# Graph network stack: linear layers, GAT, multi-head flow attention with fallback

A Trainium2 kernel in Tile, and a series of changes to it. Each change is traced through the code, then its result is given.

`fast_form` keeps the graphs' features in SBUF, runs the early layers in one pool scope, then walks a list of Heads and Out units with `flow_period(k)`, where `unit(lag)` picks the unit that is `lag` periods old. For each unit, TensorE makes scores into PSUM, and `maxima` on VectorE stores the negated masked scores in `p` with each row's minimum. Those minima go through DRAM into `topb`, `shift` subtracts them, and `exps` on ScalarE applies `AF.Exp`. `join` adds odd blocks to even ones so that `values` can use differences of value blocks, `normalize` scales the result, and `back`, `back_pool` and `store` finish an Out unit. Tile derives the waits for the data that instructions share from the traced reads and writes, and the `bufs` of each SBUF or PSUM tag bound how many of its tiles are open at once.

## The inputs

The reference program's inputs, by name, type and shape:

~~~text
x: float32 [32, 512, 64]
adj: float32 [512, 512]
L0_gnn_weight_self: float32 [64, 64]
L0_gnn_weight_neighbor: float32 [64, 64]
L0_gnn_bias: float32 [64]
L1_gnn_net_params: float32 [8192]
L2_gnn_W: float32 [64, 64]
L2_gnn_a: float32 [128]
L3_gnn_Wh: float32 [8, 64, 128]
L3_gnn_bh: float32 [8, 128]
L3_gnn_W_out: float32 [1024, 64]
L3_gnn_b_out: float32 [64]
~~~

## The kernel

This version passes the check below. Parts that the changes do not touch are left out, as marked.

~~~python
from contextlib import ExitStack
import concourse.bass as bass
import concourse.tile as tile
from concourse import mybir
from concourse.masks import make_identity
from concourse._compat import with_exitstack
F32 = mybir.dt.float32
AF = mybir.ActivationFunctionType
OP = mybir.AluOpType
AX = mybir.AxisListType
PSUM = bass.MemoryType.PSUM
P = 128
LN_EPS = 1e-5
GAT_NEG = -9000000000000000.0
FLOW_NEG = -1e16
BIG = 3.0e38
@with_exitstack
def fast_form(
    ctx: ExitStack,
    tc: tile.TileContext,
    x: bass.AP,
    adj: bass.AP,
# ... lines 23 to 34 left out
):
    nc = tc.nc
    B, N, F = x.shape
    C = N // P
    H, _, D = w_heads.shape
    G = min(8, B)
    NG = B // G
    F2 = 2 * F
    Q = P // 32
    const = ctx.enter_context(tc.tile_pool(name="const", bufs=1))
    xpool = ctx.enter_context(tc.tile_pool(name="xpool", bufs=1))
    tiny = ctx.enter_context(tc.tile_pool(name="tiny", bufs=4))
    ident = const.tile([P, P], F32, name="ident")
    make_identity(nc, ident)
    eps = const.tile([P, 1], F32, name="eps")
    nc.vector.memset(eps, LN_EPS)
    warm = tiny.tile([P, 1], F32, name="warm")
    nc.scalar.activation(warm, eps, AF.Sqrt)
    early = ctx.enter_context(tc.tile_pool(name="early", bufs=1))
    setup_ctx = ExitStack()
    setup = setup_ctx.enter_context(tc.tile_pool(name="setup", bufs=1))
    adj_p = setup.tile([P, C, C, P], F32, name="adj_p")
    adj_raw = setup.tile([P, C, N], F32, name="adj_raw", tag="raw")
    xs = [xpool.tile([P, G, C, F], F32, name=f"x{g}") for g in range(NG)]
# ... lines 59 to 66 left out
    def load_blockdiag(src, name):
        t = setup.tile([P, F2], F32, name=name)
        nc.vector.memset(t, 0.0)
        for k in range(2):
            nc.gpsimd.dma_start(t[k * F : (k + 1) * F, k * F : (k + 1) * F], src)
        return t
    ws2 = load_blockdiag(w_self, "ws2")
# ... lines 74 to 77 left out
    def load_row(src, name):
        t = setup.tile([P, F], F32, name=name)
        nc.gpsimd.dma_start(
            t, bass.AP(tensor=src.tensor, offset=src.offset, ap=[[0, P], [1, F]])
        )
        return t
    bias0_b = load_row(bias0, "bias0_b")
    a12 = const.tile([P, 2], F32, name="a12")
    b_out2 = const.tile([P, 1], F32, name="b_out2")
    wh_sb = const.tile([P, H, D], F32, name="wh_sb")
    for k in range(2):
        rows = slice(k * F, (k + 1) * F)
        nc.gpsimd.dma_start(a12[rows, :], a_gat.rearrange("(o f) -> f o", f=F))
        nc.gpsimd.dma_start(b_out2[rows, :], b_out.rearrange("(f o) -> f o", o=1))
        nc.sync.dma_start(wh_sb[rows], w_heads.rearrange("h f d -> f h d"))
    for k in range(4, G, 2):
# ... lines 94 to 96 left out
    wo_sb = const.tile([P, H, F], F32, name="wo_sb")
    nc.sync.dma_start(wo_sb, w_out.rearrange("(h d) f -> d h f", d=D))
    bh_raw = setup.tile([H, D], F32, name="bh_raw")
    nc.gpsimd.dma_start(bh_raw, b_heads)
    wgv = setup.tile([P, F + 1], F32, name="wgv")
    bh = const.tile([P, H], F32, name="bh")
    m2 = const.tile([P, H, F], F32, name="m2")
    bh01 = const.tile([P, H], F32, name="bh01")
    wa1 = setup.tile([P, P], F32, name="wa1")
    adj_t_ctx = ExitStack()
    adj_t_pool = adj_t_ctx.enter_context(tc.tile_pool(name="adjt", bufs=1))
    adj_t = adj_t_pool.tile([P, C, N], F32, name="adj_t")
    adj_f = adj_p.rearrange("p c k q -> p c (k q)")
    flow_neg = const.tile([P, C, N], F32, name="flow_neg")
    BC = B * C
    least = const.tile([P, BC + 1], F32, name="least")
    sound = const.tile([P, 2 + 2 * C], F32, name="sound")
    unsound = const.tile([1, 1], F32, name="unsound")
    least_out = const.tile([P, B // 2], F32, name="least_out")
    E_MAX = 5.0
    def masks():
        nc.vector.tensor_scalar(flow_neg, adj_f, 0.0, FLOW_NEG, op0=OP.is_equal, op1=OP.mult)
    root_d = const.tile([P, C], F32, name="root_d")
    urow = const.tile([P, N], F32, name="urow")
    def scales():
        own = tiny.tile([P, C], F32, name="own_edge")
# ... lines 123 to 130 left out
        root = tiny.tile([P, C], F32, name="root")
# ... lines 132 to 146 left out
    def judge_rows(c):
# ... lines 148 to 152 left out
        )
        nc.vector.tensor_tensor(t, t, adj_f[:, c], OP.subtract)
        nc.vector.scalar_tensor_tensor(t, t, -1.0, t, op0=OP.mult, op1=OP.max)
        nc.vector.scalar_tensor_tensor(
# ... lines 157 to 164 left out
    def halves(k):
        return slice(k * F, (k + 1) * F)
    def row_pair(name):
        return pairs_of[0].tile([P, 2, N], F32, name=name, tag="row")
    acc_of, pairs_of = [], []
    def acc(name, shape):
        return acc_of[0].tile(shape, F32, name=name, tag=acc_of[1])
    def judge():
        own = tiny.tile([P, 1], F32, name="own")
# ... lines 174 to 183 left out
    def transpose_adj(ps):
        for k in range(C):
            pt = ps.tile([P, N], F32, name="pt", tag="ps")
# ... lines 187 to 189 left out
    def gat_weights():
# ... lines 191 to 196 left out
        wa = setup.tile([P, 2], F32, name="wa")
# ... lines 198 to 200 left out
        size = tiny.tile([P, 2], F32, name="size")
# ... lines 202 to 208 left out
    def flow_weights():
        whT = pairs_of[0].tile([P, H, 2, F], F32, name="whT", tag="row")
# ... lines 211 to 233 left out
    def pair_transpose(ps_pool, sb_tile, h, tag, evac, ps_tag="ps"):
        pt = ps_pool.tile([P, N], F32, name=f"{tag}_ps", tag=ps_tag)
# ... lines 236 to 240 left out
    LATE = 7
    ROOM = 6
    tops = [const.tile([P, 32], F32, name=f"top{i}") for i in range(2)]
    for t in tops:
        nc.gpsimd.memset(t, 0.0)
    ones = const.tile([P, 32], F32, name="ones32")
    nc.gpsimd.memset(ones, 1.0)
    class Pair:
        def begin(self):
# ... lines 250 to 252 left out
        def features(self, step):
            pass
        def make_hx(self):
            pass
        def make_g(self):
            pass
        def make_gs(self):
            pass
        def judge_product(self):
            pass
        def make_v(self):
            pass
        def y_pe(self):
            pass
        def y_act(self):
            pass
        def y_dve(self):
            pass
        def back(self):
            pass
        def back_dve(self):
            pass
        def back_pool(self):
            pass
        def store(self):
            pass
        def scores(self, r):
            g, x = self.terms()
            ps = ps_s.tile([P, 2, N], F32, name="s_ps", tag="s")
            self.s_ps[r] = ps
            for k in range(2):
                nc.tensor.matmul(
                    ps[:, k], lhsT=g[halves(k), r * P : (r + 1) * P], rhs=x[halves(k), :],
                    start=True, stop=True,
                )
        def maxima(self, r):
            if r == 0:
                self.begin()
            ps = self.s_ps.pop(r)
            self.p[r] = pbuf.tile([P, 2, N], F32, name="p_att")
            for k in range(2):
                at = k * C + r
                nc.vector.tensor_tensor_reduce(
                    out=self.p[r][:, k], in0=ps[:, k], in1=flow_neg[:, r], scale=-1.0,
                    scalar=BIG, op0=OP.add, op1=OP.min, accum_out=self.top[:, at : at + 1],
                )
        def spread_out(self):
            t = tiny.tile([P, 32], F32, name="top_t")
            nc.vector.transpose(t, self.top)
            self.top_row = dram.tile([2 * C, P], F32, name="top_row")
            for q in range(Q):
                nc.sync.dma_start(
                    self.top_row[:, q * 32 : (q + 1) * 32], t[q * 32 : q * 32 + 2 * C, :]
                )
        def spread_in(self):
            self.topb = wk.tile([P, 2, N], F32, name="topb")
            nc.sync.dma_start(
                self.topb.rearrange("p k n -> p (k n)"),
                self.top_row.rearrange("(o r) p -> o (r p)", o=1).to_broadcast([P, 2 * N]),
            )
        def shift(self, r):
            nc.gpsimd.tensor_tensor(self.p[r], self.p[r], self.topb, OP.subtract)
        def exps(self, r):
            to = self.p[r]
            if r % 2:
                to = self.joined = ps_s.tile([P, 2, N], F32, name="e_ps", tag="s")
            nc.scalar.activation(to, self.p[r], AF.Exp, scale=-1.0)
        def join(self, r):
            nc.vector.tensor_tensor(self.p[r], self.joined, self.p[r - 1], OP.add)
        def values(self, j):
            if j == 0:
                self.av = ps_v.tile([P, N], F32, name="av")
            for k in range(2):
                nc.tensor.matmul(
                    self.av[halves(k), :],
                    lhsT=self.v(k, j) if j % 2 else self.less_next(k, j),
                    rhs=self.p[j][:, k],
                    start=(j == 0), stop=(j == C - 1),
                )
        def totals(self):
            ps = ps_m.tile([P, N], F32, name="tot_ps", tag="m")
            for e in range(2):
                for k in range(2):
                    q = (2 * k + e) * 32
                    nc.tensor.matmul(
                        ps[q : q + 32, :], lhsT=ones, rhs=self.p[2 * e + 1][:, k],
                        start=True, stop=True,
                    )
            self.tot = wk.tile([P, N], F32, name="tot", bufs=1)
            self.parts = tiny.tile([P, 2, 8], F32, name="parts")
            nc.scalar.copy(self.tot, ps)
        def totals_out(self, e, queue):
            rows = self.tot.rearrange("(k e r) n -> k e r n", k=2, e=2)
            queue.dma_start(
                self.parts[:, e], rows[:, e, 0].rearrange("k (g i) -> k g i", i=8)
            )
        def recips(self):
            self.rec = tiny.tile([P, 8], F32, name="rec_flow")
            nc.vector.tensor_reduce(
                self.rec, self.parts.rearrange("p e i -> p i e"), AX.X, OP.add
            )
            nc.vector.reciprocal(self.rec, self.rec)
        def recips_out(self):
            self.rec_row = dram.tile([2, N], F32, name="rec_row")
            nc.sync.dma_start(
                self.rec_row.rearrange("k (g i) -> (k g) i", i=8), self.rec
            )
        def recips_in(self):
            self.recb = wk.tile([P, N], F32, name="recb")
            for k in range(2):
                nc.sync.dma_start(
                    self.recb[halves(k), :], self.rec_row[k : k + 1, :].to_broadcast([F, N])
                )
        def normalize(self):
            self.o = wk.tile([P, N], F32, name="o_att")
            nc.vector.tensor_tensor(self.o, self.av, self.recb, OP.mult)
    class Heads(Pair):
# ... lines 370 to 374 left out
        def __init__(self, b, i):
            self.b, self.i = b, i
            self.s_ps = {}
        def features(self, step):
            b = self.b
            if self.i:
                return
            mean, rstd = (t[:, b % 2] for t in flow_stats[b // 2])
            if step == 0:
                less = tiny.tile([P, C], F32, name="less")
                nc.scalar.mul(less, mean, -1.0)
                h = Heads.hn[b] = early.tile([P, C, F], F32, name="hn3", bufs=5)
                for c in range(C):
                    nc.scalar.activation(
                        h[:, c], xs[b // G][:, b % G, c], AF.Relu, bias=less[:, c : c + 1],
                        scale=1.0,
                    )
            elif step == 1:
                h = Heads.hn[b]
                for c in range(C):
                    nc.scalar.mul(h[:, c], h[:, c], rstd[:, c : c + 1])
            elif step == 2:
                h = Heads.hn[b]
                hs = Heads.hs[b] = early.tile([P, C, 2, F], F32, name="hs3", bufs=2)
                for c in range(C):
                    nc.scalar.mul(
                        hs[:, c], h[:, c, None].to_broadcast([P, 2, F]), root_d[:, c : c + 1]
                    )
                d = Heads.hd[b] = early.tile([P, C // 2, F], F32, name="hd3", bufs=5)
                nc.gpsimd.tensor_tensor(d, h[:, 0::2], h[:, 1::2], OP.subtract)
            else:
                nc.vector.tensor_reduce(
                    least[:, b * C : (b + 1) * C], Heads.hn[b], AX.X, OP.max
                )
        def make_hx(self):
            if self.i == 0:
                Heads.hx[self.b] = pair_transpose(
                    acc_of[0], lambda n: early.tile([P, N], F32, name=n, bufs=4),
                    Heads.hs.pop(self.b), "hx", nc.scalar.copy, acc_of[1],
                )
        def make_g(self):
# ... lines 416 to 432 left out
            for k in range(2):
                u = self.pair[k]
                u.g = early.tile([P, N], F32, name="g", bufs=3)
                nc.scalar.copy(u.g, pss[k])
        def y_pe(self):
            self.y = []
            for k in range(2):
                ps = ps_m.tile([P, N], F32, name="y_ps", tag="m")
                nc.tensor.matmul(
                    ps, lhsT=wh_sb[halves(k), 2 * self.i + k, :], rhs=self.o[halves(k), :],
                    start=True, stop=True,
                )
                self.y.append(ps)
        def y_act(self):
            self.cat = row_pair("cat")
            for k in range(2):
                h = 2 * self.i + k
                nc.scalar.activation(
                    self.cat[:, k], self.y[k], AF.Identity, bias=bh01[:, h : h + 1], scale=0.01
                )
                Heads.cat[self.b, h] = self.cat[:, k]
        def y_dve(self):
            for k in range(2):
                h = 2 * self.i + k
                nc.vector.scalar_tensor_tensor(
                    self.cat[:, k], self.y[k], bh[:, h : h + 1], self.cat[:, k],
                    op0=OP.add, op1=OP.max,
                )
        def terms(self):
            return self.g, self.x
        def v(self, k, j):
            return self.hnv[:, j, :]
        def less_next(self, k, j):
            return self.hdv[:, j // 2]
    class Out(Pair):
        def __init__(self, b):
            self.b = b
            self.s_ps = {}
        def product(self, h):
            if h == 0:
                self.gps = ps_g.tile([P, N], F32, name="gT_ps")
# ... lines 474 to 479 left out
        def keep_product(self):
            self.gT = wk.tile([P, N], F32, name="gT", bufs=LATE + 1)
            nc.scalar.copy(self.gT, self.gps)
        def make_v(self):
            ps = ps_m.tile([P, C, P], F32, name="gV_ps", tag="m")
            for c in range(C):
                nc.tensor.transpose(ps[:, c], self.gT[:, c * P : (c + 1) * P], ident)
            self.gV = wk.tile([P, C, P], F32, name="gV", bufs=1)
            nc.scalar.copy(self.gV, ps)
            self.gD = wk.tile([P, C // 2, P], F32, name="gD", bufs=1)
            nc.vector.tensor_tensor(
                self.gD, ps[:, 0::2], self.gV[:, 1::2], OP.subtract
            )
        def make_gs(self):
            self.gs = wk.tile([P, N], F32, name="gs")
            nc.gpsimd.tensor_tensor(self.gs, self.gT, urow, OP.mult)
        def judge_product(self):
            nc.vector.tensor_reduce(
                least_out[:, self.b // 2 : self.b // 2 + 1], self.gT, AX.X, OP.min,
                apply_absolute_value=True,
            )
        def terms(self):
            return self.gs, self.gs
        def v(self, k, j):
            return self.gV[:, j, halves(k)]
        def less_next(self, k, j):
            return self.gD[:, j // 2, halves(k)]
        def y_act(self):
            nc.scalar.activation(self.o, self.o, AF.Identity, bias=b_out2, scale=1.0)
        def back(self):
            self.ps = ps_m.tile([P, C, 2, F], F32, name="back_ps", tag="m")
            for c in range(C):
                nc.tensor.transpose(self.ps[:, c], self.o[:, c * P : (c + 1) * P], ident)
            y = row_pair("y")
            self.y, self.w = (
                y[:, k].rearrange("p (c k f) -> p c k f", k=2, c=C) for k in range(2)
            )
            nc.scalar.activation(self.w, self.ps, AF.Copy, bias=-1.0, scale=0.01)
        def back_dve(self):
            nc.vector.scalar_tensor_tensor(
                self.y, self.ps, -1.0, self.w, op0=OP.add, op1=OP.max
            )
        def back_pool(self):
            for k in range(2):
                nc.gpsimd.tensor_tensor(
                    self.y[:, :, k], self.y[:, :, k],
                    xs[self.b // G][:, self.b % G + k], OP.add,
                )
        def store(self):
            for k in range(2):
                nc.sync.dma_start(
                    out[self.b + k].rearrange("(p c) f -> p c f", c=C), self.y[:, :, k]
                )
    def any_zero():
        def across(src, rows, name):
            ps = ps_m.tile([P, P], F32, name=name, tag="m")
            n = src.shape[0]
            nc.tensor.transpose(ps[:rows, :n], src, ident[:n, :n])
            return ps[:rows, :n]
        own = tiny.tile([P, 1], F32, name="own")
        nc.vector.tensor_reduce(own, least, AX.X, OP.min)
        two = tiny.tile([1, 2], F32, name="two")
        nc.vector.tensor_reduce(two[:, 0:1], across(own, 1, "own_ps"), AX.X, OP.min)
        best = tiny.tile([B // 2, 2], F32, name="best")
        nc.vector.tensor_reduce(
            best,
            across(least_out, B // 2, "out_ps").rearrange("b (k f) -> b k f", k=2),
            AX.X, OP.max,
        )
        worst = tiny.tile([B // 2, 1], F32, name="worst")
        nc.vector.tensor_reduce(worst, best, AX.X, OP.min)
        nc.vector.tensor_reduce(
            two[:, 1:2], across(worst, 1, "worst_ps"), AX.X, OP.min
        )
        flag = tiny.tile([1, 1], F32, name="flag")
        nc.vector.tensor_reduce(flag, two, AX.X, OP.min)
        nc.vector.scalar_tensor_tensor(
            again, flag, 0.0, unsound, op0=OP.is_equal, op1=OP.max
        )
    def planned(units, products):
        class Nothing:
            def __getattr__(self, name):
                return lambda *args: None
        nothing = Nothing()
        def period(t):
            def unit(lag):
                return units[t - lag] if 0 <= t - lag < len(units) else nothing
            now, ahead = unit(0), unit(-1)
            for r in range(2, C):
                now.scores(r)
            unit(3).recips_in()
            unit(1).shift(0)
            unit(1).exps(0)
            unit(2).totals()
            unit(2).totals_out(1, nc.scalar)
            u, h = products.get(t - 1, (None, 0))
            if u and h == H - 1:
                u.keep_product()
            unit(1).shift(2)
            unit(1).exps(2)
            for r in range(2, C):
                now.maxima(r)
            now.spread_out()
            unit(2).totals_out(0, nc.sync)
            now.spread_in()
            for r in range(2):
                ahead.scores(r)
            unit(4).y_pe()
            unit(4).y_act()
            unit(3).normalize()
            for r in range(2):
                ahead.maxima(r)
            unit(4).back()
            unit(4).y_dve()
            unit(4).back_dve()
            unit(1).shift(1)
            unit(1).exps(1)
            for j in range(C):
                unit(2).values(j)
            u, h = products.get(t, (None, 0))
            if u:
                u.product(h)
            unit(2).recips()
            unit(2).recips_out()
            unit(1).join(1)
            unit(1).shift(3)
            unit(1).exps(3)
            unit(5).back_pool()
            unit(-2).make_gs()
            unit(5).store()
            unit(1).join(3)
            unit(-3).features(3)
            unit(-2).judge_product()
            unit(1).make_v()
            unit(-4).make_hx()
            unit(-2).make_g()
            for step in range(3):
                for lag, odd in ((step - 7, 0), (step - 11, 1)):
                    u = unit(lag)
                    if getattr(u, "i", None) == 0 and u.b % 2 == odd:
                        u.features(step)
            if t == len(units):
                any_zero()
        return period
    flow = []
    due = []
    products = {}
    late = []
    for b in range(0, B, 2):
        out_unit = Out(b)
        for i in range(H // 2):
            pair = [Heads(b + k, i) for k in range(2)]
            for k in range(2):
# ... lines 633 to 635 left out
                if k:
                    for e in range(2):
                        products[len(flow) + 3 + e] = out_unit, 2 * i + e
                if due and len(flow) >= due[0][0]:
                    v = due.pop(0)[1]
                    (flow if v.b < B - 2 - 2 * LATE else late).append(v)
        due.append((len(flow) + LATE, out_unit))
    flow += late + [due.pop()[1]]
    assert not due and len(late) == LATE
    flow_period = planned(flow, products)
    flow_stats = [None] * (B // 2)
    with (
        tc.tile_pool(name="pairs_a", bufs=H + 3) as pairs,
        tc.tile_pool(name="ln_a", bufs=3) as lnp,
        tc.tile_pool(name="h_a", bufs=6) as hap,
        tc.tile_pool(name="work_a", bufs=2) as work,
        tc.tile_pool(name="ps_a", bufs=4, space=PSUM) as ps_t,
        tc.tile_pool(name="ps_o", bufs=2, space=PSUM) as ps_o,
        tc.tile_pool(name="ps_g", bufs=2, space=PSUM) as ps_g,
    ):
        M = B // 2
        def pair_of(i):
            b = 2 * i
            return xs[b // G][:, b % G : b % G + 2]
        def centre(to, i):
            x4 = pair_of(i)
            mean = tiny.tile([P, 2, C], F32, name="mean", bufs=B // 2 + 12)
            nc.vector.tensor_reduce(mean, x4, AX.X, OP.add)
            nc.vector.tensor_scalar(mean, mean, 1.0 / F, None, op0=OP.mult)
            nc.vector.tensor_tensor(
                to, x4, mean[:, :, :, None].to_broadcast([P, 2, C, F]), OP.subtract
            )
            return mean
        class Norm:
            def __init__(self, i):
                self.i = i
            def a(self):
                self.h = hap.tile([P, C, 2, F], F32, name="hn")
                self.hv = self.h.rearrange("p c k f -> p k c f")
                centre(self.hv, self.i)
            def square(self):
                self.sq = lnp.tile([P, 2, C, F], F32, name="sq")
                nc.scalar.activation(self.sq, self.hv, AF.Square)
# ... lines 679 to 685 left out
        class Spread:
            def __init__(self):
                self.var = tiny.tile([P, 4, 2, C], F32, name="var")
                self.norms = []
            def add(self, n):
                nc.vector.tensor_reduce(self.var[:, len(self.norms)], n.sq, AX.X, OP.add)
                self.norms.append(n)
            def root(self):
                self.m = len(self.norms)
                if self.m:
                    self.std = tiny.tile([P, 4, 2, C], F32, name="std")
                    nc.scalar.activation(
                        self.std[:, : self.m], self.var[:, : self.m], AF.Sqrt,
                        bias=eps, scale=1.0 / F,
                    )
            def turn(self):
                if self.m:
                    rstd = tiny.tile([P, 4, 2, C], F32, name="rstd", bufs=B // 2 + 9)
# ... lines 704 to 706 left out
        def neighbours(lhs):
            p = ps_t.tile([P, N], F32, name="nt_ps", tag="ps")
# ... lines 709 to 713 left out
        def copied(p, tag):
            t = work.tile([P, N], F32, name=tag, bufs=1 + (tag == "nt1b"))
            nc.scalar.copy(t, p)
            return t
        def flipped(h, tag):
            return pair_transpose(
                ps_t, lambda n: work.tile([P, N], F32, name=n, bufs=1), h, tag,
                nc.scalar.copy,
            )
        def project(terms, tag):
            p = ps_o.tile([P, C, 2, F], F32, name=tag, tag="po")
            for c in range(C):
                for i, (t, w) in enumerate(terms):
                    nc.tensor.matmul(
# ... lines 728 to 730 left out
                        start=(i == 0),
                        stop=(i == len(terms) - 1),
                    )
            return p
        class Gat:
            def __init__(self, i, h):
                self.i, self.h = i, h
            def flip(self):
                self.ht = flipped(self.h, "ht2")
            def prepare(self):
                self.wh_ps = [
                    ps_t.tile([P, C, F + 1], F32, name="wh_ps", tag="ps") for b in range(2)
# ... lines 743 to 750 left out
                e1 = ps_t.tile([P, N], F32, name="e1_ps", tag="ps")
# ... lines 752 to 756 left out
                self.v = work.tile([P, 2 * C, F + 1], F32, name="v")
                self.q = tiny.tile([P, 2 * C], F32, name="q")
# ... lines 759 to 772 left out
            def scores(self, part):
                self.s = getattr(self, "s", []) + [row_pair("s") for b in range(C // 2)]
                for b in range(part * C, (part + 1) * C):
                    nc.vector.scalar_tensor_tensor(
                        self.s[b // 2][:, b % 2], self.c, self.q[:, b : b + 1],
                        mask_t[b // C][:, b % C], op0=OP.max, op1=OP.mult,
                    )
            def values(self, rows=range(C)):
                if 0 in rows:
                    self.acc = [
                        ps_g.tile([P, C, F + 1], F32, name="acc") for k in range(2)
                    ]
                for r in rows:
                    for b in range(2 * C):
                        for k in range(2):
                            nc.tensor.matmul(
                                self.acc[k][:, r],
                                lhsT=self.s[b // 2][halves(k), b % 2, r * P : (r + 1) * P],
                                rhs=self.v[halves(k), b],
                                start=(b == 0), stop=(b == 2 * C - 1),
                            )
            def end(self):
                self.read()
                self.rest()
            def read(self):
                rec = tiny.tile([P, 2, C], F32, name="rec")
                self.sq = o = work.tile([P, 2, C, F], F32, name="o")
# ... lines 800 to 817 left out
        nt1b, z, po0 = {}, {}, {}
        def make(store, i):
            if 0 <= i < M:
                store[i] = Norm(i)
                return store[i]
        acc_of[:] = ps_t, "ps"
        pairs_of[:] = [pairs]
# ... lines 825 to 842 left out
        def middle(nt1):
            po = project([(nt1, wl2[0])], "po1a")
            z = work.tile([P, C, F2], F32, name="z", bufs=1)
            nc.scalar.activation(z, po.rearrange("p c b f -> p c (b f)"), AF.Relu)
            return z
        def slot(k, more):
            l0, l1 = 0 <= k < M, 0 <= k - 2 < M
            if l0:
                x2 = pair_of(k).rearrange("p k c f -> p (k c) f")
                nc.gpsimd.tensor_tensor(
                    x2, x2, bias0_b[:, None, :].to_broadcast([P, 2 * C, F]), OP.add
                )
# ... lines 855 to 923 left out
        def fill(n):
            p = ps_t.tile([P, N], F32, name="fill_ps", tag="ps")
# ... lines 926 to 1003 left out
        mask_t = [
            setup.tile([P, C, N], F32, name=f"mask{b}", tag=("raw", "mask")[b])
# ... lines 1006 to 1039 left out
    pairs_of[:] = [ctx.enter_context(tc.tile_pool(name="pairs_b", bufs=H - 2))]
    pbuf = ctx.enter_context(tc.tile_pool(name="pbuf", bufs=4 * C - 2))
    wk = ctx.enter_context(tc.tile_pool(name="work_b", bufs=2))
    dram = ctx.enter_context(
        tc.tile_pool(name="dram", bufs=4, space=bass.MemoryType.DRAM)
    )
    ps_s = ctx.enter_context(tc.tile_pool(name="ps_s", bufs=2, space=PSUM))
    ps_m = ctx.enter_context(tc.tile_pool(name="ps_m", bufs=2, space=PSUM))
    ps_g = ctx.enter_context(tc.tile_pool(name="ps_g", bufs=1, space=PSUM))
    ps_v = ctx.enter_context(tc.tile_pool(name="ps_v", bufs=1, space=PSUM))
# ... lines 1050 to 1058 left out
    ):
        for k in range(-1, len(flow) + ROOM):
            flow_period(k)
@with_exitstack
# ... lines 1063 to 1078 left out
):
    nc = tc.nc
    B, N, F = x.shape
    C = N // P
    H, _, D = w_heads.shape
    G = min(8, B)
    NG = B // G
    F2 = 2 * F
    const = ctx.enter_context(tc.tile_pool(name="const", bufs=1))
    xpool = ctx.enter_context(tc.tile_pool(name="xpool", bufs=1))
    tiny = ctx.enter_context(tc.tile_pool(name="tiny", bufs=4))
    adj_p = const.tile([P, C, C, P], F32, name="adj_p")
    setup_ctx = ExitStack()
    setup = setup_ctx.enter_context(tc.tile_pool(name="setup", bufs=1))
    adj_raw = setup.tile([P, C, N], F32, name="adj_raw")
    nc.sync.dma_start(adj_raw, adj.rearrange("(p c) m -> p c m", c=C))
    xs = []
    for g in range(NG):
        xg = xpool.tile([P, G, C, F], F32, name=f"x{g}")
# ... lines 1098 to 1100 left out
    def load_blockdiag(src, name):
        t = const.tile([P, F2], F32, name=name)
        nc.vector.memset(t, 0.0)
        for k in range(2):
            nc.gpsimd.dma_start(t[k * F : (k + 1) * F, k * F : (k + 1) * F], src)
        return t
    ws2 = load_blockdiag(w_self, "ws2")
# ... lines 1108 to 1111 left out
    def load_row(src, name):
        t = const.tile([P, F], F32, name=name)
        nc.gpsimd.dma_start(
            t, bass.AP(tensor=src.tensor, offset=src.offset, ap=[[0, P], [1, F]])
        )
# ... lines 1117 to 1119 left out
    a1 = const.tile([P, 2], F32, name="a1")
    nc.vector.memset(a1, 0.0)
    a2 = const.tile([P, 1], F32, name="a2")
    wh_sb = const.tile([P, H, D], F32, name="wh_sb")
    for k in range(2):
        rows = slice(k * F, (k + 1) * F)
        nc.gpsimd.dma_start(a1[rows, k : k + 1], a_gat[0:F].rearrange("(f o) -> f o", o=1))
        nc.gpsimd.dma_start(a2[rows, :], a_gat[F : 2 * F].rearrange("(f o) -> f o", o=1))
        nc.gpsimd.dma_start(wh_sb[rows], w_heads.rearrange("h f d -> f h d"))
    wo_sb = const.tile([P, H, F], F32, name="wo_sb")
    nc.gpsimd.dma_start(wo_sb, w_out.rearrange("(h d) f -> d h f", d=D))
    bh_raw = setup.tile([H, D], F32, name="bh_raw")
    nc.gpsimd.dma_start(bh_raw, b_heads)
    ident = const.tile([P, P], F32, name="ident")
    make_identity(nc, ident)
    eps = const.tile([P, 1], F32, name="eps")
    nc.vector.memset(eps, LN_EPS)
    a2b = const.tile([P, P], F32, name="a2b")
# ... lines 1138 to 1141 left out
    wgT2 = const.tile([P, F2], F32, name="wgT2")
    bh = const.tile([P, H], F32, name="bh")
    adj_t_ctx = ExitStack()
    adj_t_pool = adj_t_ctx.enter_context(tc.tile_pool(name="adjt", bufs=1))
    adj_t = adj_t_pool.tile([P, C, N], F32, name="adj_t")
    with tc.tile_pool(name="ps_setup", bufs=2, space=PSUM) as ps:
        for k in range(C):
            pt = ps.tile([P, N], F32, name="pt")
# ... lines 1150 to 1152 left out
        pw = ps.tile([P, N], F32, name="pt")
        nc.tensor.transpose(pw[:, :P], wg2, ident)
        nc.vector.tensor_copy(wgT2, pw[:, :P])
        pb = ps.tile([P, N], F32, name="pt")
        nc.tensor.transpose(pb[:, :H], bh_raw, ident[:H, :H])
        nc.vector.tensor_copy(bh, pb[:, :H])
    def stats(pool, g):
# ... lines 1160 to 1162 left out
        mean = tiny.tile([P, nb], F32, name="mean", bufs=NG + 1)
        nc.vector.tensor_reduce(mean, x3, AX.X, OP.add)
        nc.vector.tensor_scalar(mean, mean, 1.0 / F, None, op0=OP.mult)
        sq = pool.tile([P, nb, F], F32, name="sq")
        nc.vector.tensor_tensor(
            sq, x3, mean[:, :, None].to_broadcast([P, nb, F]), OP.subtract
        )
        nc.gpsimd.tensor_tensor(sq, sq, sq, OP.mult)
        var = tiny.tile([P, nb], F32, name="var")
        nc.vector.tensor_reduce(var, sq, AX.X, OP.add)
        std = tiny.tile([P, nb], F32, name="std")
        nc.scalar.activation(std, var, AF.Sqrt, bias=eps, scale=1.0 / F)
        rstd = tiny.tile([P, nb], F32, name="rstd", bufs=NG + 1)
        nc.vector.reciprocal(rstd, std)
        return mean, rstd
    def norm(pool, g, j, st):
        mean, rstd = st
        h = pool.tile([P, C, 2, F], F32, name="hn")
        for k in range(2):
            b = 2 * j + k
            cols = slice(b * C, (b + 1) * C)
            nc.vector.tensor_tensor(
                h[:, :, k, :], xs[g][:, b],
                mean[:, cols, None].to_broadcast([P, C, F]), OP.subtract,
            )
            nc.vector.scalar_tensor_tensor(
# ... lines 1189 to 1192 left out
    def pair_transpose(ps_pool, sb_pool, h, tag, evac):
        pt = ps_pool.tile([P, N], F32, name=f"{tag}_ps", tag="ps")
        for c in range(C):
            nc.tensor.transpose(pt[:, c * P : (c + 1) * P], h[:, c], ident)
        t = sb_pool.tile([P, N], F32, name=tag)
# ... lines 1198 to 1200 left out
    with (
        tc.tile_pool(name="ln_a", bufs=2) as lnp,
        tc.tile_pool(name="h_a", bufs=G // 2 + 2) as hap,
        tc.tile_pool(name="work_a", bufs=3) as wk,
        tc.tile_pool(name="ps_a", bufs=4, space=PSUM) as ps_t,
        tc.tile_pool(name="ps_o", bufs=4, space=PSUM) as ps_o,
    ):
        def neighbours(lhs, tag):
            p = ps_t.tile([P, N], F32, name=f"{tag}_ps", tag="ps")
# ... lines 1210 to 1213 left out
            t = wk.tile([P, N], F32, name=tag)
            nc.scalar.copy(t, p)
            return t
        def project(terms, tag):
            p = ps_o.tile([P, C, 2, F], F32, name=tag, tag="po")
            for c in range(C):
                for i, (t, w) in enumerate(terms):
                    nc.tensor.matmul(
# ... lines 1222 to 1224 left out
                        start=(i == 0),
                        stop=(i == len(terms) - 1),
                    )
            return p
        for g in range(NG):
            xg = xs[g]
            st = stats(lnp, g)
            hs = [norm(hap, g, j, st) for j in range(G // 2)]
            nc.gpsimd.tensor_tensor(
                xg.rearrange("p b c f -> p (b c) f"),
                xg.rearrange("p b c f -> p (b c) f"),
# ... lines 1236 to 1247 left out
            for j in range(G // 2):
                h = norm(hap, g, j, st)
                nt = neighbours(lambda k: h[:, k], "nt1")
                for i, w in enumerate(wl2):
                    po = project([(nt, w)], f"po1_{i}")
                    if i < len(wl2) - 1:
                        z = wk.tile([P, C, F2], F32, name="z")
# ... lines 1255 to 1264 left out
    soft = ctx.enter_context(tc.tile_pool(name="soft", bufs=2))
    wk = ctx.enter_context(tc.tile_pool(name="work_b", bufs=2))
    ps_s = ctx.enter_context(tc.tile_pool(name="ps_s", bufs=2, space=PSUM))
    ps_t = ctx.enter_context(tc.tile_pool(name="ps_t", bufs=2, space=PSUM))
    ps_v = ctx.enter_context(tc.tile_pool(name="ps_v", bufs=2, space=PSUM))
    ps_p = ctx.enter_context(tc.tile_pool(name="ps_p", bufs=2, space=PSUM))
    cap_ctx = ExitStack()
    cap_pool = cap_ctx.enter_context(tc.tile_pool(name="cap", bufs=1))
    cap = cap_pool.tile([P, C, N], F32, name="cap")
    adj_f = adj_p.rearrange("p c k q -> p c (k q)")
    nc.vector.tensor_scalar(cap, adj_f, 0.0, GAT_NEG, op0=OP.is_le, op1=OP.mult)
    for r in range(C):
        capb = soft.tile([P, N], F32, name="t_att")
        nc.vector.tensor_scalar(capb, adj_f[:, r], 0.0, BIG, op0=OP.is_gt, op1=OP.mult)
        nc.vector.tensor_tensor(cap[:, r], cap[:, r], capb, OP.add)
    class Unit:
        wide = False
        def begin(self):
            self.p = soft.tile([P, C, N], F32, name="p_att", bufs=3)
            self.sum = tiny.tile([P, C], F32, name="sum_att")
            self.negmax = tiny.tile([P, C], F32, name="negmax")
        def exp(self, r, logits, sign):
            nc.scalar.activation(
                self.p[:, r, :],
                logits,
                AF.Exp,
                bias=self.negmax[:, r : r + 1],
                scale=sign,
                accum_out=self.sum[:, r : r + 1],
            )
        def normalize(self):
            rec = tiny.tile([P, C], F32, name="rec")
            nc.vector.reciprocal(rec, self.sum)
            for r in range(C):
                nc.gpsimd.tensor_scalar(
                    self.p[:, r, :], self.p[:, r, :], rec[:, r : r + 1], 1.0,
                    op0=OP.mult, op1=OP.mult,
                )
        def transpose(self, j):
            if j == 0:
                self.pt = soft.tile([P, C, N], F32, name="pt_att")
            ps = ps_t.tile([P, N], F32, name="pt_ps")
# ... lines 1307 to 1311 left out
        def values(self, j):
            if self.wide:
                if j == 0:
                    self.av = ps_v.tile([P, N], F32, name="av", tag="av")
                nc.tensor.matmul(
                    self.av, lhsT=self.v(j), rhs=self.pt[:, j, :],
                    start=(j == 0), stop=(j == C - 1),
                )
            elif j == C - 1:
                self.av = ps_v.tile([P, C, F], F32, name="av_n", tag="av")
                for c in range(C):
                    for k in range(C):
                        nc.tensor.matmul(
                            self.av[:, c, :],
                            lhsT=self.pt[:, k, c * P : (c + 1) * P],
                            rhs=self.v(k),
                            start=(k == 0),
                            stop=(k == C - 1),
                        )
            if j == C - 1:
                self.end()
    def flow_rows(u, r, lhsT, rhs):
        ps = ps_s.tile([P, N], F32, name="s_ps")
        nc.tensor.matmul(ps, lhsT=lhsT, rhs=rhs, start=True, stop=True)
        s = soft.tile([P, N], F32, name="s_att")
        nc.vector.tensor_tensor(s, ps, adj_f[:, r, :], OP.mult)
        t = soft.tile([P, N], F32, name="t_att")
        nc.vector.tensor_scalar(t, s, 0.0, FLOW_NEG, op0=OP.is_equal, op1=OP.mult)
        ns = soft.tile([P, N], F32, name="ns_att")
# ... lines 1341 to 1345 left out
    class Gat(Unit):
        pair = {}
        def __init__(self, b):
            self.b = b
        def prep(self):
            b = self.b
            k = b % 2
            if k == 0:
                h = norm(wk, b // G, (b % G) // 2, gat_stats[b // G])
                ht = pair_transpose(ps_p, wk, h, "ht2", nc.vector.tensor_copy)
                pw = ps_p.tile([P, N], F32, name="wht_ps", tag="ps")
                nc.tensor.matmul(pw, lhsT=wgT2, rhs=ht, start=True, stop=True)
                wht = wk.tile([P, N], F32, name="wht")
                nc.vector.tensor_copy(wht, pw)
                pv = ps_p.tile([P, C, F2], F32, name="wh_ps", tag="ps")
# ... lines 1361 to 1365 left out
                wh = wk.tile([P, C, F2], F32, name="wh2")
                nc.scalar.copy(wh, pv)
                pe = ps_p.tile([P, C, 2], F32, name="e1_ps", tag="ps")
# ... lines 1369 to 1373 left out
                e1 = tiny.tile([P, C, 2], F32, name="e1")
# ... lines 1375 to 1379 left out
            pe2 = ps_p.tile([P, N], F32, name="e2_ps", tag="ps")
            nc.tensor.matmul(pe2, lhsT=a2b[rows, :], rhs=q["wht"][rows, :], start=True, stop=True)
            self.e2 = wk.tile([P, N], F32, name="e2")
            nc.scalar.copy(self.e2, pe2)
        def front(self, r):
            if r == 0:
                self.begin()
            e = soft.tile([P, N], F32, name="s_att")
            nc.vector.tensor_scalar(e, self.e2, self.e1[:, r, self.k : self.k + 1], None, op0=OP.add)
            l = soft.tile([P, N], F32, name="t_att")
            nc.vector.scalar_tensor_tensor(l, e, 0.2, e, op0=OP.mult, op1=OP.max)
            m = soft.tile([P, N], F32, name="ns_att")
# ... lines 1392 to 1394 left out
        def v(self, j):
            return self.wh[:, j, self.k * F : (self.k + 1) * F]
        def end(self):
            av = self.av
            lo = wk.tile([P, C, F], F32, name="lo")
# ... lines 1400 to 1404 left out
    class Head(Unit):
# ... lines 1406 to 1408 left out
        def __init__(self, b, h):
            self.b, self.h = b, h
        def prep(self):
# ... lines 1412 to 1423 left out
            pt = ps_p.tile([P, N], F32, name="hT_ps", tag="ps")
            nc.tensor.matmul(pt, lhsT=w, rhs=hx, start=True, stop=True)
            self.hT = wk.tile([P, N], F32, name="hT", bufs=3)
            nc.vector.tensor_copy(self.hT, pt)
            pv = ps_p.tile([P, C, D], F32, name="hV_ps", tag="ps")
# ... lines 1429 to 1432 left out
            self.hV = wk.tile([P, C, D], F32, name="hV", bufs=4)
# ... lines 1434 to 1438 left out
        def v(self, j):
            return self.hV[:, j, :]
        def end(self):
            o = wk.tile([P, N], F32, name="o_att")
            nc.scalar.activation(o, self.av, AF.Identity, bias=bh[:, self.h : self.h + 1])
            cat = wk.tile([P, N], F32, name="cat", bufs=H + 5)
            nc.vector.scalar_tensor_tensor(cat, o, 0.01, o, op0=OP.mult, op1=OP.max)
            Head.cat[self.b].append(cat)
    class Out(Unit):
        def __init__(self, b):
            self.b = b
        def prep(self):
            cat = Head.cat[self.b]
            pt = ps_p.tile([F, N], F32, name="g_ps", tag="ps")
# ... lines 1453 to 1456 left out
            self.gT = wk.tile([F, N], F32, name="gT")
            nc.vector.tensor_copy(self.gT, pt)
            pv = ps_p.tile([P, C, F], F32, name="gV_ps", tag="ps")
            for c in range(C):
                nc.tensor.transpose(pv[:, c], self.gT[:, c * P : (c + 1) * P], ident[:F, :F])
            self.gV = wk.tile([P, C, F], F32, name="gV")
# ... lines 1463 to 1467 left out
        def v(self, j):
            return self.gV[:, j, :]
        def end(self):
            o = wk.tile([P, C, F], F32, name="o_out")
# ... lines 1472 to 1478 left out
    LAG = 3
    def run(units):
        units = units + [None] * 3
        units[0].prep()
        for k in range(len(units) * C):
            i, r = divmod(k, C)
            if units[i]:
                units[i].front(r)
                if r == C - 1:
                    units[i].normalize()
            for back, step in ((C + LAG, "transpose"), (C + LAG + 1, "values")):
                if k >= back:
                    u, j = divmod(k - back, C)
                    if units[u]:
                        getattr(units[u], step)(j)
            if r == 1 and i + 1 < len(units) and units[i + 1]:
                units[i + 1].prep()
    run([Gat(b) for b in range(B)])
    cap_ctx.close()
    with tc.tile_pool(name="ln_c", bufs=1) as lnp:
# ... lines 1499 to 1507 left out
def gnn_stack_kernel(tc: tile.TileContext, *args: bass.AP):
    nc = tc.nc
    with tc.tile_pool(name="flag", bufs=1) as pool:
        again = pool.tile([1, 1], mybir.dt.int32, name="again")
# ... lines 1512 to 1514 left out
_INS = [
# ... lines 1516 to 1521 left out
def kernel(**inputs):
# ... lines 1523 to 1529 left out
    for name in _INS:
        a = _np.ascontiguousarray(inputs[name])
        arrays[f"in_{name}_dram"] = a
        args.append(
            nc.dram_tensor(
# ... lines 1535 to 1538 left out
    args.append(nc.dram_tensor("out_0_dram", shape, _mybir.dt.float32, kind="ExternalOutput").ap())
# ... lines 1540 to 1544 left out
~~~

## The check

Each version is built for the chip and then run in the instruction-level simulator with its race detector on. The run must end, and the outputs must be finite and agree with the reference within bounds. A version can fail by a data race (a PSUM bank conflict among them), a semaphore race, a deadlock, NaN or inf, wrong values, a read of memory that it has not written, or a refusal by the build. The simulator fills memory that was never written with NaN and refuses most reads of bytes that still belong to an earlier tile. Tile gives a tile its slot at its first write; tiles of one tag take their slots in the order in which the code first writes them, while other ready work may be reordered; a deadlock over slots is found when the kernel is built.

## Change 1, to the kernel above

~~~diff
--- before.py
+++ after.py
@@ -264,6 +264,8 @@
             pass
         def y_pe(self):
             pass
+        def bias(self):
+            pass
         def y_act(self):
             pass
         def y_dve(self):
@@ -310,8 +312,8 @@
                 self.topb.rearrange("p k n -> p (k n)"),
                 self.top_row.rearrange("(o r) p -> o (r p)", o=1).to_broadcast([P, 2 * N]),
             )
-        def shift(self, r):
-            nc.gpsimd.tensor_tensor(self.p[r], self.p[r], self.topb, OP.subtract)
+        def shift(self, r, engine):
+            engine.tensor_tensor(self.p[r], self.p[r], self.topb, OP.subtract)
         def exps(self, r):
             to = self.p[r]
             if r % 2:
@@ -504,7 +506,7 @@
             return self.gV[:, j, halves(k)]
         def less_next(self, k, j):
             return self.gD[:, j // 2, halves(k)]
-        def y_act(self):
+        def bias(self):
             nc.scalar.activation(self.o, self.o, AF.Identity, bias=b_out2, scale=1.0)
         def back(self):
             self.ps = ps_m.tile([P, C, 2, F], F32, name="back_ps", tag="m")
@@ -568,15 +570,19 @@
             for r in range(2, C):
                 now.scores(r)
             unit(3).recips_in()
-            unit(1).shift(0)
-            unit(1).exps(0)
+            unit(6).store()
+            unit(4).bias()
+            if t != 1:
+                unit(1).shift(0, nc.gpsimd)
+                unit(1).exps(0)
             unit(2).totals()
             unit(2).totals_out(1, nc.scalar)
             u, h = products.get(t - 1, (None, 0))
             if u and h == H - 1:
                 u.keep_product()
-            unit(1).shift(2)
-            unit(1).exps(2)
+            if t != 1:
+                unit(1).shift(2, nc.gpsimd)
+                unit(1).exps(2)
             for r in range(2, C):
                 now.maxima(r)
             now.spread_out()
@@ -589,11 +595,17 @@
             unit(3).normalize()
             for r in range(2):
                 ahead.maxima(r)
+            if t == 1:
+                for r in (0, 2, 1, 3):
+                    unit(1).shift(r, nc.vector)
+                    if r < 3:
+                        unit(1).exps(r)
             unit(4).back()
             unit(4).y_dve()
             unit(4).back_dve()
-            unit(1).shift(1)
-            unit(1).exps(1)
+            if t != 1:
+                unit(1).shift(1, nc.gpsimd)
+                unit(1).exps(1)
             for j in range(C):
                 unit(2).values(j)
             u, h = products.get(t, (None, 0))
@@ -602,11 +614,11 @@
             unit(2).recips()
             unit(2).recips_out()
             unit(1).join(1)
-            unit(1).shift(3)
+            if t != 1:
+                unit(1).shift(3, nc.gpsimd)
             unit(1).exps(3)
             unit(5).back_pool()
             unit(-2).make_gs()
-            unit(5).store()
             unit(1).join(3)
             unit(-3).features(3)
             unit(-2).judge_product()
@@ -618,7 +630,7 @@
                     u = unit(lag)
                     if getattr(u, "i", None) == 0 and u.b % 2 == odd:
                         u.features(step)
-            if t == len(units):
+            if t == len(units) + 1:
                 any_zero()
         return period
     flow = []
~~~

The change gives Out's bias its own method called nearer the top of the same period, moves store and any_zero one period later, and runs the first unit's shifts on the vector engine after the maxima. Two things are to be checked: whether every `row` slot of `pairs_b` that the later `store` holds is freed before a write that needs it, and whether `units[0]` gets each `shift` before its `exps` in period 1.

In the flow periods `row_pair` is called in `y_act` ("cat") and `back` ("y"), both on `unit(4)`. An Out unit at index i opens `y` in period i+4 and `back_pool` finishes it in period i+5. The old `store` stood below the `unit(4)` calls of period i+5; the new one stands above those of period i+6. Neither of these calls lies between the two places, so opens and closes keep their traced order on the `H - 2` slots. The last unit's store falls in period `len(flow) + 5`, the last of `range(-1, len(flow) + ROOM)`, and `any_zero` at `len(units) + 1` is inside it too.

In period 1 the `t != 1` guards skip the gpsimd shifts. The loop over `(0, 2, 1, 3)` calls `shift` before `exps` for 0, 2 and 1, and shifts 3; the unguarded `exps(3)` follows below. `topb` came from `now.spread_in()` in period 0, and `maxima` wrote all four `p` by then. Each block is shifted once, then exponentiated once.

`unit(4).bias()` comes after the previous period's `normalize` and before `back`.

Verdict: it passes the check.

Result: the version passed the check.

## Change 2, on top of change 1

~~~diff
--- before.py
+++ after.py
@@ -605,7 +605,7 @@
             unit(4).back_dve()
             if t != 1:
                 unit(1).shift(1, nc.gpsimd)
-                unit(1).exps(1)
+            unit(1).exps(1)
             for j in range(C):
                 unit(2).values(j)
             u, h = products.get(t, (None, 0))
~~~

The change takes `unit(1).exps(1)` out of the `t != 1` guard, so period 1 calls it here as well as in its own loop. Two things are to be checked: whether `self.p[1]` still holds the shifted scores, not their exponentials, at each `exps(1)`, and whether each `e_ps` tile under tag `s` of `ps_s` gives its slot back in the order of first writes.

In period 1 `unit(1)` is `units[0]`. The loop calls `shift(1, nc.vector)` and then `exps(1)`. Since 1 is odd, `exps` takes the branch `to = self.joined = ps_s.tile(...)`, so `AF.Exp` reads `self.p[1]` and writes PSUM. The next traced write of `self.p[1]` is `unit(1).join(1)`, which stands below the second `exps(1)`. Both calls therefore read the same shifted scores and produce the same exponentials. `join(1)` then uses the tile of the second call, to which `self.joined` now points.

Tag `s` has two slots. Before these calls, `ahead.maxima(r)` has read both `s_ps` tiles of `ahead.scores(r)`. The first `e_ps` has one accessor, its own activation, and can be released when that ends. The second is held until `join(1)`. The `e_ps` of `exps(3)` is third and can take the slot of the first, whose release waits for no later instruction; `join(3)` closes it. At most two are open, each release depends only on code traced before the next write that needs the slot, and no wait closes a circle.

Verdict: it passes the check.

Result: the version passed the check.

## Change 3, on top of change 1

~~~diff
--- before.py
+++ after.py
@@ -574,7 +574,7 @@
             unit(4).bias()
             if t != 1:
                 unit(1).shift(0, nc.gpsimd)
-                unit(1).exps(0)
+            unit(1).exps(0)
             unit(2).totals()
             unit(2).totals_out(1, nc.scalar)
             u, h = products.get(t - 1, (None, 0))
~~~

The change takes `unit(1).exps(0)` out of the `t != 1` guard, so period 1 calls it near its start as well as in its later loop. Two things are to be checked: whether `self.p[0]` has `topb` subtracted before any `exps(0)` reads it, and whether `AF.Exp` is applied to `self.p[0]` exactly once before `join` and `values` use it.

In period 1 `unit(1)` is `units[0]`. Its `p[0]` was written in period -1 by `ahead.maxima(r)`: with `scale=-1.0` and `op0=OP.add` it holds the negated sum of score and `flow_neg`. The call `unit(1).shift(0, nc.gpsimd)` is still under `if t != 1`, so it is skipped. The unguarded `exps(0)` follows with nothing subtracted, and 0 is even, so `AF.Exp` with `scale=-1.0` overwrites `p[0]` in place.

Subtracting `topb` is meant to bring every entry to about 0 or above, which keeps the exponential near or below 1. Here a masked entry gives 0, but an unmasked one gives e to its raw score. That score is a dot product over the `F` rows of `halves(k)` which no printed line caps, and float32 ends near e to the 88.7. Larger scores become inf in `p[0]`.

A second fault follows: the loop later shifts these exponentials and applies `AF.Exp` again, so finite entries are wrong too. It is met later, because it reads what the early activation wrote.

Verdict: it produces NaN or inf.

Result: the version produced NaN or inf.

~~~text
NonfiniteError: dt.float32@p_att_4009_set:[[1024, 128], [1, 1024]]_acted has 2222 nonfinite elements, 1.69525146484375%
~~~

## Change 4, on top of change 1

~~~diff
--- before.py
+++ after.py
@@ -619,6 +619,7 @@
             unit(1).exps(3)
             unit(5).back_pool()
             unit(-2).make_gs()
+            unit(5).store()
             unit(1).join(3)
             unit(-3).features(3)
             unit(-2).judge_product()
@@ -630,7 +631,7 @@
                     u = unit(lag)
                     if getattr(u, "i", None) == 0 and u.b % 2 == odd:
                         u.features(step)
-            if t == len(units) + 1:
+            if t == len(units):
                 any_zero()
         return period
     flow = []
~~~

The change adds a `unit(5).store()` after `make_gs` while `unit(6).store()` stays, and calls `any_zero` at `t == len(units)`. Two things are to be checked: whether both stores of a unit read a finished `self.y` and their writes to the same rows of `out` are ordered, and whether `least` and `least_out` are fully written before `any_zero` reads them.

For an Out unit at index i, `back_dve` writes `self.y` in period i+4 and `unit(5).back_pool()` adds `xs` to it in period i+5. The added `unit(5).store()` stands below that call, and `unit(6).store()` runs one period later; no printed method writes `self.y` in between. Both read the finished tile and write the same rows of `out` with the same bytes. The Trainium skill's DMA page says that a shared queue does not order two DMAs, only the completion semaphore does. Tile puts that wait on the second store, since the two form a write-after-write pair. The `row` slot is still released by the `unit(6)` call, as in the version it starts from.

In the flow periods `least` is written by `unit(-3).features(3)` and `least_out` by `unit(-2).judge_product()`. Their lags are negative, so for the last index `len(units) - 1` they fall in periods `len(units) - 4` and `len(units) - 3`; after that `unit` returns `nothing`. At `t == len(units)` every such write is already traced, and the reductions in `any_zero` wait for it. The kernel above, which passes, calls `any_zero` in this same period.

Verdict: it passes the check.

Result: the version passed the check.
